# A change to a kernel

A Trainium2 kernel in raw Bass. Each change is traced through the code before it is run; then its result is given, and at the end why.

## The inputs

From the reference program:

~~~python
kernel_name = 'mk_decoder_preln_d2_seqx_r8_d6f03a'
~~~

The reference program's inputs, by name, type and shape:

~~~text
x: float32 [32, 56, 128]
ctx_1024: float32 [32, 1500, 128]
L0_attn_Wq: float32 [128, 128]
L0_attn_Wk: float32 [128, 128]
L0_attn_Wv: float32 [128, 128]
L0_attn_rel_table: float32 [255, 16]
L0_attn_gamma: float32 [128]
L0_attn_beta: float32 [128]
L0_xattn_Wq: float32 [128, 1024]
L0_xattn_bq: float32 [1024]
L0_xattn_Wk: float32 [128, 1024]
L0_xattn_bk: float32 [1024]
L0_xattn_Wv: float32 [128, 1024]
L0_xattn_bv: float32 [1024]
L0_xattn_Wo: float32 [1024, 128]
L0_xattn_bo: float32 [128]
L0_ffn_Wg: float32 [128, 8]
L0_ffn_W1: float32 [8, 128, 512]
L0_ffn_b1: float32 [8, 512]
L0_ffn_W2: float32 [8, 512, 128]
L0_ffn_b2: float32 [8, 128]
L1_attn_k1: float32 [16, 128]
L1_attn_k2: float32 [16, 128]
L1_attn_k3: float32 [16, 128]
L1_attn_a1: float32 [16, 64, 1]
L1_attn_a2: float32 [16, 64, 1]
L1_attn_b1: float32 [16, 64, 1]
L1_attn_b2: float32 [16, 64, 1]
L1_attn_c: float32 [16, 64, 1]
L1_attn_value_weight: float32 [16, 128, 64]
L1_attn_output_weight: float32 [16, 128, 64]
L1_xattn_Wq: float32 [128, 128]
L1_xattn_Wk: float32 [128, 128]
L1_xattn_Wv: float32 [128, 128]
L1_xattn_Wo: float32 [128, 128]
L1_ffn_shared_gate: float32 [256, 128]
L1_ffn_shared_up: float32 [256, 128]
L1_ffn_shared_down: float32 [128, 256]
L1_ffn_gate_w: float32 [8, 128, 256]
L1_ffn_up_w: float32 [8, 128, 256]
L1_ffn_down_w: float32 [8, 256, 128]
L1_ffn_router_w: float32 [8, 128]
L1_ffn_routing_bias: float32 [8]
~~~

## The kernel

This version passes the check below. Parts that the changes do not touch are left out, as marked.

~~~python
import numpy as np
import concourse.bass as bass
from contextlib import ExitStack
from concourse import mybir
ALU = mybir.AluOpType
ACT = mybir.ActivationFunctionType
F32 = mybir.dt.float32
BF16 = mybir.dt.bfloat16
F16 = mybir.dt.float16
AX = mybir.AxisListType.X
B, S, D, H = 32, 56, 128, 16
NT = 16
# ... lines 13 to 20 left out
    def wait_ge(self, sem, n):
        if self.had.get(id(sem), 0) < n:
            self.had[id(sem)] = n
            self.e.wait_ge(sem, n)
class Signal:
    def __init__(self, sem, base, step):
        self.sem, self.base, self.step = sem, base, step
    def __call__(self, n):
        return self.sem, self.base + self.step * n
class Stage:
    def __init__(self, **parts):
        self.parts = parts
    def run(self, engine, e, w):
        if engine in self.parts:
            self.parts[engine](e, w)
def decoder(nc, a, out):
    with ExitStack() as ctx:
# ... lines 38 to 46 left out
        ps = ctx.enter_context(nc.psum_tensor("ps", [128, 8, 512], F32))
# ... lines 48 to 79 left out
        def ln_scale(e, w, k, t):
# ... lines 81 to 84 left out
            e.tensor_scalar(xn[:, n % 4, :], XR[:, t, :], mv[:, t, 0:1], rs[:, t:t + 1],
                            ALU.subtract, ALU.mult).then_inc(ln_x.sem, 1)
# ... lines 87 to 104 left out
        def final_pe(e, w, k, t, free, banks=(7, 7)):
            if t:
                ln_turn(e, w, k, t - 1, banks[(t - 1) % 2], free)
            if t == NT - 1:
                ln_turn(e, w, k, t, banks[t % 2], free)
        def final_act(e, w, k, t, banks=(7, 7)):
            if t:
                ln_copy(e, w, k, t - 1, banks[(t - 1) % 2])
            if t == NT - 1:
                ln_copy(e, w, k, t, banks[t % 2])
        free = [None] * 8
# ... lines 116 to 128 left out
        def l0_attn():
# ... lines 130 to 153 left out
            doubled, v_mm, v_cp = signal("doubled", 8), signal("v_mm", 8), signal("v_cp", 8)
# ... lines 155 to 181 left out
            def pe(e, w):
# ... lines 183 to 196 left out
                def project(n):
                    w.wait_ge(*w_in(3))
                    w.wait_ge(*ln_out(4 * n + 4))
                    sl = slice(512 * n, 512 * n + 512)
                    for bk, wt, mm, cp in ((2, wq, q_mm, q_cp), (3, wk, k_mm, k_cp)):
                        if free[bk]:
                            w.wait_ge(*free[bk])
                        e.matmul(ps[:, bk, :], wt, xT[:, sl], start=True, stop=True).then_inc(mm.sem, 1)
                        free[bk] = cp(n + 1)
                    for v in (2 * n, 2 * n + 1):
                        bk = 4 + v % 4
                        w.wait_ge(*doubled(v + 1))
                        if free[bk]:
                            w.wait_ge(*free[bk])
                        for i in range(4):
                            m = e.matmul(ps[0:112, bk, 128 * i:128 * i + 128],
                                         xd[:, v % 2, i].rearrange("p f s -> p (f s)"), wv, start=True, stop=True)
                        m.then_inc(v_mm.sem, 1)
                        free[bk] = v_cp(v + 1)
                for n in range(5):
                    if n < 4:
                        for t in range(4 * n, 4 * n + 4):
                            final_pe(e, w, 0, t, free, (0, 1))
# ... lines 220 to 229 left out
                    if n:
                        project(n - 1)
                scores(0)
                for t in range(NT + 5):
                    if t + 1 < NT:
                        scores(t + 1)
                    if t == 1:
                        w.wait_ge(*v_cp(8))
# ... lines 238 to 272 left out
                    if t == NT + 1:
                        stages[1].parts["front_pe"](e, w)
            def dve(e, w):
                for n in range(6):
# ... lines 277 to 287 left out
                    if n >= 2:
                        w.wait_ge(*par_in(1))
                        for v in (2 * n - 4, 2 * n - 3):
                            w.wait_ge(*v_mm(v + 1))
                            e.tensor_tensor(Vb[0:112, 4 * v:4 * v + 4, :, 0:16],
                                            ps[0:112, 4 + v % 4, :].rearrange("p (b c n) -> p b c n", b=4, c=8),
                                            pm[0:112].rearrange("p (c n) -> p c n", c=8).unsqueeze(1)
                                            .broadcast_to([112, 4, 8, 16]), ALU.mult).then_inc(v_cp.sem, 1)
                for t in range(NT + 5):
                    v = t - 3
                    if 0 <= v < NT:
# ... lines 299 to 304 left out
                        e.tensor_tensor(o[:, v % 2, :].rearrange("p (c j d) -> p c j d", c=8, j=2),
                                        pv[:, :, 0:16].rearrange("p c (j d) -> p c j d", j=2),
                                        rc[:, v % 2].unsqueeze(3).broadcast_to([128, 8, 2, 8]), ALU.mult).then_inc(divided.sem, 1)
# ... lines 308 to 329 left out
                    if t == 2:
                        stages[1].parts["prep_dve"](e, w)
# ... lines 332 to 334 left out
                    if 0 <= v < NT:
# ... lines 336 to 338 left out
                        e.tensor_scalar(y[:, v % 2, :], o[:, v % 2, :], mv[:, v, 0:1], rs[:, v:v + 1],
                                        ALU.subtract, ALU.mult).then_inc(post_y.sem, 1)
                    if t >= 5:
                        ln_scale(e, w, 1, t - 5)
                    if t == NT + 2:
                        stages[1].parts["front_dve"](e, w)
            def act(e, w):
                for n in range(5):
                    if n < 4:
                        for t in range(4 * n, 4 * n + 4):
                            final_act(e, w, 0, t, (0, 1))
# ... lines 350 to 356 left out
                for t in range(NT + 5):
# ... lines 358 to 375 left out
                    if t == NT + 2:
                        stages[1].parts["front_act"](e, w)
            def pool(e, w):
                def heads(t):
# ... lines 380 to 384 left out
                    e.tensor_tensor(Km[:, t % 2], k.unsqueeze(2).broadcast_to([128, 2, 8, 56]),
                                    hm.unsqueeze(1).unsqueeze(3).broadcast_to([128, 2, 8, 56]), ALU.mult).then_inc(heads_p.sem, 1)
# ... lines 387 to 403 left out
                for t in range(NT + 5):
# ... lines 405 to 412 left out
                    if t == NT:
                        stages[1].parts["prep_pool"](e, w)
                    if 0 <= v < NT:
                        w.wait_ge(*gb_in(2))
                        w.wait_ge(*post_y(v + 1))
                        e.tensor_tensor(y[:, v % 2, :], y[:, v % 2, :], gam, ALU.mult).then_inc(post_g.sem, 1)
# ... lines 419 to 424 left out
        def l0_xattn():
# ... lines 426 to 454 left out
            v_mm, v_cp = signal("v_mm", B), signal("v_cp", B)
# ... lines 456 to 466 left out
            def prep_dve(e, w):
                w.wait_ge(*xw_in(len(loads)))
                e.tensor_scalar(mskb, msk, 8.0, None, ALU.mult).then_inc(consts.sem, 1)
# ... lines 470 to 487 left out
            def pe_values(e, w, t):
                wr = wv.rearrange("p (c r d) -> p r c d", c=8, r=2)
                for b in range(2):
# ... lines 491 to 495 left out
                    free[V_BANK + b] = v_cp(2 * t + b + 1)
            def front_pe(e, w):
# ... lines 498 to 508 left out
            def pe(e, w):
# ... lines 510 to 534 left out
                def apply(t):
                    w.wait_ge(*v_cp(2 * t + 2))
# ... lines 537 to 548 left out
                def project(t):
                    w.wait_ge(*free[O_BANK])
                    for c in range(8):
                        w.wait_ge(*c_cp(2 * t + c // 4 + 1))
                        m = e.matmul(ps[:, O_BANK, 0:128], CT[:, c, :], wo[:, c, :], start=(c == 0), stop=(c == 7))
                    m.then_inc(projected.sem, 1)
                    free[O_BANK] = joined(t + 1)
                for t in range(NT + 2):
# ... lines 557 to 566 left out
                    if 1 <= t <= NT:
                        project(t - 1)
# ... lines 569 to 586 left out
            def front_dve(e, w):
                dve_queries(e, w, 0)
                dve_keys(e, w, 0)
            def dve(e, w):
                queries, keys = (lambda t, f=f: f(e, w, t) for f in (dve_queries, dve_keys))
                for t in range(NT + 2):
# ... lines 593 to 621 left out
                    if t == NT:
                        stages[2].parts["prep_dve"](e, w)
            def act_values(e, w, t):
                if t >= 2:
                    w.wait_ge(*applied(2 * t - 2))
                for b in range(2):
                    w.wait_ge(*v_mm(2 * t + b + 1))
                    e.copy(V[0:120, t % 2, b, :], ps[0:120, V_BANK + b, :]).then_inc(v_cp.sem, 1)
# ... lines 630 to 657 left out
            def pool(e, w):
# ... lines 659 to 661 left out
                for t in range(NT + 1):
                    if t < NT:
# ... lines 664 to 666 left out
                        e.tensor_tensor(Ei, Ei, rc[:, i].rearrange("p c r -> p (c r)").unsqueeze(2).broadcast_to([128, 16, 56]),
                                        ALU.mult).then_inc(divided.sem, 1)
                    if t >= 1:
                        ln_power(e, w, 2, t - 1)
            return Stage(load=load, prep_pool=prep_pool, prep_dve=prep_dve, front_pe=front_pe, front_dve=front_dve,
                         front_act=front_act, pe=pe, dve=dve, act=act, pool=pool,
                         end=lambda: [ln_t(48), ln_x(48), ln_out(48), ln_inv(48)])
        def one_hot(e, w, cur, M, t1, t8, rev, best, c):
# ... lines 675 to 679 left out
            e.tensor_tensor(t8, t8, rev.unsqueeze(1).broadcast_to([128, NT, 8]), ALU.mult).then_inc(best.sem, 1)
# ... lines 681 to 685 left out
        def top1(e, w, L, M, t1, t8, L2, rev, best):
            one_hot(e, w, L, M, t1, t8, rev, best, 0)
            e.tensor_scalar(t8, M, -3e38, None, ALU.mult).then_inc(best.sem, 1)
# ... lines 689 to 695 left out
        def experts(xT, order, nchunk, up, down, bias, gate, W, final, due, mid_pe, mid_dve, chores):
# ... lines 697 to 714 left out
            dense = lambda v: v.rearrange("p (b s) -> p b s", b=8)
            def used(j):
                n, i = divmod(j, ne)
                return summed(n * (ne - 1) + i) if i else scaled(j + 1)
            def turn_weights(e, w):
                w.wait_ge(*weighed(1))
                w.wait_ge(*free[6])
                e.transpose(ps[:, 6, 0:128], W, ident[:, :]).then_inc(w_turn.sem, 1)
                free[6] = w_cp(1)
            def copy_weights(e, w):
                w.wait_ge(*w_turn(1))
                e.tensor_copy(wT, ps[:, 6, 0:128]).then_inc(w_cp.sem, 1)
            def sp(e, w):
                w.wait_ge(*w_cp(1))
                e.dma_start(wd.rearrange("x (t p) -> (x t) p", t=NT), wT).then_inc(wd_out.sem, 16)
                w.wait_ge(*wd_out(1))
                for n in range(4):
                    for g in range(4):
                        if n:
                            w.wait_ge(*scaled((n - 1) * ne + lead + 2 * g + 2))
                        e.dma_start(WB[:, 2 * g:2 * g + 2, :], wd[2 * g:2 * g + 2, 512 * n:512 * n + 512]
                                    .unsqueeze(0).broadcast_to([128, 2, 512])).then_inc(wb_in[g].sem, 16)
                    if n == 1 and final:
                        stages[3].parts["load_rest"](e, w)
                    if n and not final:
                        store(e, w, n - 1)
                if not final:
                    store(e, w, 3)
            def store(e, w, n):
                ov = out.rearrange("(t h) s d -> h s t d", h=2)
                w.wait_ge(*acc_add(n + 1))
                for h in range(2):
                    e.dma_start(ov[h][:, 4 * n:4 * n + 4, :], XR[64 * h:64 * h + S, 4 * n:4 * n + 4, :]).then_inc(stored.sem, 16)
            def pe(e, w):
                def turn(n):
                    w.wait_ge(*free[6])
                    w.wait_ge(*summed((n + 1) * (ne - 1)))
                    for i in range(4):
                        m = e.transpose(ps[:, 6, 128 * i:128 * i + 128], acc[:, n % 2, 128 * i:128 * i + 128], ident[:, :])
                    m.then_inc(acc_turn.sem, 1)
                    free[6] = acc_add(n + 1)
                nb = 0
                for k in range(K + 1):
                    if k < K:
                        n, i = divmod(k, ne)
                        x = order[i]
                        rhs = real(xT[:, 512 * n:512 * n + 512])
                        for c in range(nchunk):
                            for wt in ([gate, up] if gate else [up]):
                                bk = nb % 4
                                nb += 1
                                if free[bk]:
                                    w.wait_ge(*free[bk])
                                e.matmul(ps[:, bk, 0:448], wt(x, c), rhs, start=True, stop=True).then_inc(up_mm.sem, 1)
                                free[bk] = (hidden if gate and wt is up else gated)(nchunk * k + c + 1)
                    mid_pe(e, w, k)
                    if k >= 1:
                        j = k - 1
                        n, i = divmod(j, ne)
                        x = order[i]
                        bk = 4 + j % 2
                        w.wait_ge(*(hidden if gate else gated)(nchunk * (j + 1)))
                        if free[bk]:
                            w.wait_ge(*free[bk])
                        for c in range(nchunk):
                            m = e.matmul(ps[:, bk, 0:448], down(x, c), hT[:, j % 2, c, :], start=(c == 0), stop=(c == nchunk - 1))
                        m.then_inc(down_mm.sem, 1)
                        free[bk] = y_cp(j + 1)
                        if n and i == 2:
                            turn(n - 1)
                        if n and final and i in (5, 6):
                            for t in range(2):
                                final_pe(e, w, 3, 4 * (n - 1) + 2 * (i - 5) + t, free, (7, 7))
                if final:
                    stages[3].parts["front_pe"](e, w, 0)
                turn(3)
                if final:
# ... lines 792 to 797 stand in the diff
                    if k < K:
                        x = order[k % ne]
                        for c in range(nchunk):
                            if gate:
                                if nchunk * k + c >= 2:
                                    w.wait_ge(*hidden(nchunk * k + c - 1))
                                w.wait_ge(*up_mm(nb + 1))
                                e.activation(sg[:, c % 2, :], ps[:, nb % 4, 0:448], ACT.Silu, bias=0.0, scale=1.0) \
                                    .then_inc(gated.sem, 1)
                                nb += 2
                            else:
                                if k >= 2:
                                    w.wait_ge(*down_mm(k - 1))
                                w.wait_ge(*up_mm(nb + 1))
                                e.activation(hT[:, k % 2, c, :], ps[:, nb % 4, 0:448], ACT.Gelu, bias=bias(x, c), scale=1.0) \
                                    .then_inc(gated.sem, 1)
                                nb += 1
                    if k >= 1:
                        j = k - 1
                        n, i = divmod(j, ne)
                        if j >= NY:
                            w.wait_ge(*used(j - NY))
                        w.wait_ge(*down_mm(j + 1))
                        if gate:
                            e.copy(Y[:, j % NY, :], ps[:, 4 + j % 2, 0:448]).then_inc(y_cp.sem, 1)
                        else:
                            e.activation(Y[:, j % NY, :], ps[:, 4 + j % 2, 0:448], ACT.Identity, bias=bias(order[i], None),
                                         scale=1.0).then_inc(y_cp.sem, 1)
                        if n and final and i in (5, 6):
                            for t in range(2):
                                final_act(e, w, 3, 4 * (n - 1) + 2 * (i - 5) + t, (7, 7))
                    if k in chores["act"]:
                        stages[3].parts["chore_act"](e, w, chores["act"][k])
                if final:
# ... lines 832 to 838 stand in the diff
                    n, i = divmod(j, ne)
                    x = order[i]
                    y = dense(Y[:, j % NY, :])
                    o = y if i else real(acc[:, n % 2, :])
                    if i == 0:
                        w.wait_ge(*acc_zero(1))
                        if n >= 2:
                            w.wait_ge(*acc_turn(n - 1))
                    w.wait_ge(*y_cp(j + 1))
                    if x < 8:
                        w.wait_ge(*wb_in[x // 2](n + 1))
                        e.tensor_tensor(o, y, real(WB[:, x, :]), ALU.mult).then_inc(scaled.sem, 1)
                    else:
                        e.tensor_copy(o, y).then_inc(scaled.sem, 1)
                def add(j):
                    n, i = divmod(j, ne)
                    if i:
                        o = real(acc[:, n % 2, :])
                        w.wait_ge(*scaled(j + 1))
                        if i > 1:
                            w.wait_ge(*summed(n * (ne - 1) + i - 1))
                        e.tensor_tensor(o, o, dense(Y[:, j % NY, :]), ALU.add).then_inc(summed.sem, 1)
                    if n and i == 2:
                        rows(n - 1)
                def rows(n):
                    r = XR[:, 4 * n:4 * n + 4, :]
                    w.wait_ge(*acc_turn(n + 1))
                    e.tensor_tensor(r, ps[:, 6, :].rearrange("p (t n) -> p t n", t=4), r, ALU.add).then_inc(acc_add.sem, 1)
                    if final:
# ... lines 868 to 875 stand in the diff
                        if k >= 2:
                            w.wait_ge(*down_mm(k - 1))
                        for c in range(nchunk):
                            i = nchunk * k + c
                            w.wait_ge(*gated(i + 1))
                            w.wait_ge(*up_mm(2 * i + 2))
                            e.tensor_tensor(hT[:, k % 2, c, :], ps[:, (2 * i + 1) % 4, 0:448], sg[:, c % 2, :], ALU.mult) \
                                .then_inc(hidden.sem, 1)
                    mid_dve(e, w, k)
                    while done < min(due(k), K):
                        weigh(done)
                        if done:
                            add(done - 1)
                        done += 1
                    if k in chores["dve"]:
                        stages[3].parts["chore_dve"](e, w, chores["dve"][k])
                add(K - 1)
                rows(3)
            def pool(e, w):
                e.memset(acc, 0.0).then_inc(acc_zero.sem, 1)
                if final:
                    for t in range(NT):
                        ln_power(e, w, 3, t)
            return pe, dve, act, pool, sp, turn_weights, copy_weights, weighed, [acc_add(4), scaled(K), y_cp(K)]
        def l0_ffn():
            wg = mem(8)
            w1 = mem(8 * 512).rearrange("p (e f) -> p e f", e=8)
            w2 = mem(8 * 512).rearrange("p (e c n) -> p e c n", e=8, c=4)
            b1 = mem(32).rearrange("p (e c) -> p e c", e=8)
            b2 = mem(8)
            rev = mem(8)
            val = mem(1)
            tri = mem(128)
            trib, oneb = mem(128, BF16), mem(128, BF16)
            Mb = [mem(128, BF16).rearrange("p (t e) -> p t e", t=NT) for _ in range(2)]
            L, G, L2, t8, M1, M2, K1, K2 = small8(8)
            W = mem(128)
            t1, t2, t3 = mem(NT), mem(NT), mem(NT)
            xT = XT[0]
            p = "L0_ffn_"
            loads = [(wg, a[p + "Wg"]), (w1, a[p + "W1"].rearrange("e d f -> d e f")),
                     (w2, a[p + "W2"].rearrange("e (c f) d -> f e c d", c=4)),
                     (b1, a[p + "b1"].rearrange("e f c -> f e c")), (b2, a[p + "b2"]),
                     (rev, a["c_rev"]), (val, a["c_valid"]), (tri, a["c_tristrict"])]
            f0_in = signal("f0_in", len(loads), 16)
            ones_set, tri_cast = signal("ones_set", 1), signal("tri_cast", 1)
            routed, logits = signal("routed", 1), signal("logits", 1)
            gates, gate_exp, best, picked = signal("gates", 5), signal("gate_exp", 1), signal("best", 12), signal("picked", 2)
            counted, kept = signal("counted", 2), signal("kept", 5)
            weigh = signal("weigh", 6)
            def count(e, w):
                w.wait_ge(*ones_set(1))
                w.wait_ge(*tri_cast(1))
                w.wait_ge(*picked(2))
                for k in range(2):
                    bk = 6 + k
                    cnt = ps[:, bk, 0:128].rearrange("p (t e) -> p t e", t=NT)
                    w.wait_ge(*free[bk])
                    e.matmul(cnt, trib, Mb[k], start=True, stop=False, skip_group_check=True)
                    for t in range(NT - 1):
                        m = e.matmul(cnt[:, t + 1:NT, :], oneb, Mb[k][:, t:t + 1, :].broadcast_to([128, NT - 1 - t, 8]),
                                     start=False, stop=(k == 0 and t == NT - 2), skip_group_check=True)
                    if k == 1:
                        for t in range(NT):
                            m = e.matmul(cnt, oneb, Mb[0][:, t:t + 1, :].broadcast_to([128, NT, 8]), start=False,
                                         stop=(t == NT - 1), skip_group_check=True)
                    m.then_inc(counted.sem, 1)
                    free[bk] = kept((1, 3)[k])
            def mid_pe(e, w, k):
                if k == 1:
                    count(e, w)
                if k == 2:
                    turn_weights(e, w)
            x_pe, x_dve, x_act, x_pool, x_sp, turn_weights, copy_weights, weighed, _ = experts(
                xT, range(8), 4, lambda x, c: w1[:, x, 128 * c:128 * c + 128], lambda x, c: w2[:, x, c, :],
                lambda x, c: b2[:, x:x + 1] if c is None else b1[:, x, c:c + 1], None, W, True, lambda k: k, mid_pe,
# ... lines 952 to 957 left out
            def prep_dve(e, w):
                w.wait_ge(*f0_in(len(loads)))
                e.tensor_copy(trib, tri).then_inc(tri_cast.sem, 1)
# ... lines 961 to 969 left out
            def dve(e, w):
# ... lines 971 to 982 left out
                e.tensor_tensor(G, G, b8(t2), ALU.mult).then_inc(gates.sem, 1)
                top1(e, w, L, M1, t1, t8, L2, rev, best)
                one_hot(e, w, L2, M2, t1, t8, rev, best, 7)
                for k in range(2):
                    e.tensor_scalar(Mb[k], (M1, M2)[k], val, None, ALU.mult).then_inc(picked.sem, 1)
                for k in range(2):
# ... lines 989 to 992 left out
                    e.tensor_tensor((K1, K2)[k], (K1, K2)[k], (M1, M2)[k], ALU.mult).then_inc(kept.sem, 1)
# ... lines 994 to 997 left out
                e.tensor_tensor(t8, t8, G, ALU.mult).then_inc(weigh.sem, 1)
# ... lines 999 to 1005 left out
                e.tensor_tensor(G, G, b8(t3), ALU.mult).then_inc(weigh.sem, 1)
                w.wait_ge(*weigh(6))
                e.tensor_tensor(W.rearrange("p (e t) -> p t e", e=8), G, K1, ALU.mult).then_inc(weighed.sem, 1)
# ... lines 1009 to 1018 left out
        def l1_attn():
# ... lines 1020 to 1022 left out
            tri = mem(128)
# ... lines 1024 to 1028 left out
            U, O = spare[:, 0:2], spare[:, 2:4]
            Vs = mem(2 * 1024).rearrange("p (i n) -> p i n", i=2)
# ... lines 1031 to 1035 left out
            loads = [(vw, a[p + "value_weight"]), (ow, a[p + "output_weight"]), (k3, a[p + "k123"]),
                     (tri, a["c_tri"]), (nv, a["c_n"])]
# ... lines 1038 to 1041 left out
            z_mm, v_mm, z_step, z_exp, v_cp, u_mul = (signal(n, c) for n, c in (("z_mm", 2), ("v_mm", 16), ("z_step", 6),
                                                                             ("z_exp", 2), ("v_cp", 16), ("u_mul", 16)))
            runz_mm = signal("runz_mm", 2)
            run_mm, d_step, o_mul, o2_mul, o_add = (signal(n, c) for n, c in (("run_mm", 16), ("d_step", 12), ("o_mul", 16),
                                                                         ("o2_mul", 16), ("o_add", 16)))
            turned, o_cp, projected, joined = signal("turned", 32), signal("o_cp", 32), signal("projected", 16), signal("joined", 16)
            h16 = lambda v: v.rearrange("p (h k) -> p h k", h=16)
            wide = lambda v: v.unsqueeze(2).broadcast_to([128, 16, 64])
# ... lines 1050 to 1059 left out
            def chore_dve(e, w, i):
# ... lines 1061 to 1064 left out
                if part == 0:
                    w.wait_ge(*a1_in(len(loads)))
                    w.wait_ge(*a2_in(3 + 2 * r))
                    e.scalar_tensor_tensor(ar, A_, nv, ar, ALU.mult, ALU.add).then_inc(angle.sem, 1)
                    w.wait_ge(*angle(5 * r + 1))
                    e.tensor_scalar(ai, ar, 1.0 / TWO_PI, 12582912.0, ALU.mult, ALU.add).then_inc(angle.sem, 1)
                    w.wait_ge(*angle(5 * r + 2))
                    e.tensor_scalar(ai, ai, 12582912.0, None, ALU.subtract).then_inc(angle.sem, 1)
                elif part == 1:
                    w.wait_ge(*angle(5 * r + 3))
                    e.scalar_tensor_tensor(ar, ai, -6.28125, ar, ALU.mult, ALU.add).then_inc(angle.sem, 1)
                    w.wait_ge(*angle(5 * r + 4))
                    e.scalar_tensor_tensor(ar, ai, -(TWO_PI - 6.28125), ar, ALU.mult, ALU.add).then_inc(angle.sem, 1)
                    w.wait_ge(*angle(5 * r + 5))
                    e.tensor_scalar(ar, ar, 3.1415925, -3.1415925, ALU.min, ALU.max).then_inc(p2_clip.sem, 1)
                else:
                    w.wait_ge(*sine(r + 1))
                    e.tensor_tensor(ar, ar, C_, ALU.mult).then_inc(total.sem, 1)
                    w.wait_ge(*total(2 * r + 1))
                    e.tensor_reduce(Pk, h16(ar), AX, ALU.add).then_inc(total.sem, 1)
                    if r:
                        w.wait_ge(*total(4))
                        e.tensor_scalar(P2, P2, 20.0, -20.0, ALU.min, ALU.max).then_inc(p2_clip.sem, 1)
            def chore_act(e, w, i):
                r, part = divmod(i, 3)
                if r < 2 and part == 1:
                    w.wait_ge(*p2_clip(r + 1))
                    e.activation(ar, ar, ACT.Sin, bias=0.0, scale=1.0).then_inc(sine.sem, 1)
            Z_BANK, X_BANK = 2, 7
            F_BANKS = (3, 5)
            def factors(e, w, t):
                g, i = divmod(t, 8)
                bk = F_BANKS[g]
                w.wait_ge(*ln_out(48 + t + 1))
                if i == 0 and free[bk]:
                    w.wait_ge(*free[bk])
                m = e.matmul(ps[:, bk, 48 * i:48 * i + 48], xT[:, 128 * t:128 * t + 128], k3, start=True, stop=True)
                if i == 7:
                    m.then_inc(z_mm.sem, 1)
                    free[bk] = z_step(3 * g + 2)
            def project(e, w, t):
                lhs = xT[:, 128 * t:128 * t + 128]
                w.wait_ge(*ln_out(48 + t + 1))
                for bk in range(2):
                    if free[bk]:
                        w.wait_ge(*free[bk])
                    m = e.matmul(ps[:, bk, :], lhs, vw[:, 512 * bk:512 * bk + 512], start=True, stop=True)
                m.then_inc(v_mm.sem, 1)
                free[0] = free[1] = v_cp(t + 1)
            def clip(e, w, g):
                zs = ps[:, F_BANKS[g], 0:384].rearrange("p (t k) -> p t k", t=8)
                zg = z[:, 8 * g:8 * g + 8]
                w.wait_ge(*z_mm(g + 1))
                e.tensor_tensor(zg[:, :, 0:16], zs[:, :, 0:16], P1.unsqueeze(1).broadcast_to([128, 8, 16]), ALU.add) \
                    .then_inc(z_step.sem, 1)
                e.tensor_scalar(zg[:, :, 16:48], zs[:, :, 16:48], 20.0, -20.0, ALU.min, ALU.max).then_inc(z_step.sem, 1)
                w.wait_ge(*z_step(3 * g + 1))
                e.tensor_scalar(zg[:, :, 0:16], zg[:, :, 0:16], 20.0, -20.0, ALU.min, ALU.max).then_inc(z_step.sem, 1)
            def exponent(e, w, g):
                w.wait_ge(*z_step(3 * g + 3))
                e.activation(z[:, 8 * g:8 * g + 8], z[:, 8 * g:8 * g + 8], ACT.Exp, bias=0.0, scale=1.0).then_inc(z_exp.sem, 1)
            def values_out(e, w, t):
                if t >= 2:
                    w.wait_ge(*u_mul(t - 1))
                    w.wait_ge(*o2_mul(t - 1))
                w.wait_ge(*v_mm(t + 1))
                e.copy(Vs[:, t % 2].rearrange("p (b n) -> p b n", b=2), ps[:, 0:2, :]).then_inc(v_cp.sem, 1)
            def denominators(e, w, g):
                zg = z[:, 8 * g:8 * g + 8]
                dg = den[:, 8 * g:8 * g + 8]
                diag, more = zg[:, :, 16:32], zg[:, :, 32:48]
                s = 6 * g
                w.wait_ge(*z_exp(g + 1))
                w.wait_ge(*p2_exp(1))
                e.tensor_tensor(more, more, P2.unsqueeze(1).broadcast_to([128, 8, 16]), ALU.mult).then_inc(d_step.sem, 1)
                w.wait_ge(*d_step(s + 1))
                w.wait_ge(*runz_mm(g + 1))
                e.tensor_tensor(dg, ps[:, Z_BANK, 128 * g:128 * g + 128].rearrange("p (t n) -> p t n", t=8), more, ALU.mult) \
                    .then_inc(d_step.sem, 1)
                w.wait_ge(*d_step(s + 2))
                e.tensor_tensor(dg, dg, diag, ALU.add).then_inc(d_step.sem, 1)
                w.wait_ge(*d_step(s + 3))
                e.reciprocal(dg, dg).then_inc(d_step.sem, 1)
# ... lines 1148 to 1162 stand in the diff
                    e.activation(P2, P2, ACT.Exp, bias=0.0, scale=1.0).then_inc(p2_exp.sem, 1)
                else:
# ... lines 1165 to 1183 stand in the diff
                        if free[5 + hf]:
                            w.wait_ge(*free[5 + hf])
                        for c in range(4):
                            k = 4 * hf + c
                            m = e.transpose(ps[:, 5 + hf, 128 * c:128 * c + 128], O[:, t % 2, 128 * k:128 * k + 128], ident[:, :])
                        m.then_inc(turned.sem, 1)
                        free[5 + hf] = o_cp(2 * t + hf + 1)
                def output(t):
                    w.wait_ge(*free[X_BANK])
                    for c in range(8):
                        w.wait_ge(*o_cp(2 * t + c // 4 + 1))
# ... lines 1195 to 1211 stand in the diff
                    if 2 <= t <= NT + 1:
                        turn(t - 2)
                    if 3 <= t <= NT + 2:
                        output(t - 3)
            def dve(e, w):
# ... lines 1217 to 1228 stand in the diff
                    if 0 <= u < NT:
                        if u >= 2:
                            w.wait_ge(*turned(2 * u - 2))
                        w.wait_ge(*run_mm(u + 1))
                        w.wait_ge(*d_step(6 * (u // 8) + 6))
                        e.tensor_tensor(h16(O[:, u % 2]), ps[:, 3:5, :].rearrange("p b (h k) -> p (b h) k", h=8),
                                        wide(z[:, u, 32:48]), ALU.mult).then_inc(o_mul.sem, 1)
                        w.wait_ge(*o_mul(u + 1))
                        w.wait_ge(*o2_mul(u + 1))
                        e.tensor_tensor(O[:, u % 2], O[:, u % 2], O2, ALU.add).then_inc(o_add.sem, 1)
                    u = t - 3
                    if 0 <= u < NT:
                        w.wait_ge(*projected(u + 1))
                        e.tensor_tensor(XR[:, u, :], ps[:, X_BANK, 0:128], XR[:, u, :], ALU.add).then_inc(joined.sem, 1)
                        w.wait_ge(*joined(u + 1))
                        ln_stats(e, w, 4, u)
                    stages[4].parts["early_dve"](e, w, t)
                    if t == 1:
                        clip(e, w, 1)
                    if t == 4:
                        denominators(e, w, 1)
            def act(e, w):
                for t in range(1, NT + 4):
                    if t < NT:
                        values_out(e, w, t)
                    if t == 3:
                        exponent(e, w, 1)
                    stages[4].parts["early_act"](e, w, t, ("keys", "values"))
                    if t >= 4:
                        ln_copy(e, w, 4, t - 4, X_BANK)
                    u = t - 2
                    if 0 <= u < NT:
                        if u >= 2:
                            w.wait_ge(*projected(u - 1))
                        for hf in range(2):
                            w.wait_ge(*turned(2 * u + hf + 1))
                            e.copy(OT[:, u % 2, 4 * hf:4 * hf + 4, :], ps[:, 5 + hf, :].rearrange("p (c n) -> p c n", c=4)) \
                                .then_inc(o_cp.sem, 1)
                    stages[4].parts["early_act"](e, w, t, ("high",))
            def pool(e, w):
                between = stages[4].parts["between"]
                for t in range(NT + 3):
                    stages[4].parts["early_pool"](e, w, t, ("total",))
                    if t < NT:
                        w.wait_ge(*v_cp(t + 1))
                        w.wait_ge(*d_step(6 * (t // 8) + 6))
                        if t:
                            w.wait_ge(*o_add(t))
                        e.tensor_tensor(h16(O2), h16(Vs[:, t % 2]), wide(z[:, t, 16:32]), ALU.mult).then_inc(o2_mul.sem, 1)
                        between.append(o2_mul(t + 1))
                    if t >= 3:
                        ln_power(e, w, 4, t - 3)
                        between.append(ln_inv(64 + t - 3 + 1))
                    if t < 4:
                        stages[4].parts["chore_pool"](e, w, t)
                    stages[4].parts["early_pool"](e, w, t, ("sine", "low"))
            def sp(e, w):
                stages[4].parts["early_sp"](e, w)
            return Stage(load=load, load_rest=load_rest, front_pe=front_pe, front_dve=front_dve, front_act=front_act,
                         chore_dve=chore_dve, chore_act=chore_act, sp=sp, pe=pe, dve=dve, act=act, pool=pool,
                         end=lambda: [ln_t(80), ln_x(80), ln_out(80), ln_inv(80)])
        def l1_xattn():
            wq, wqr, wk, wv, wo = (mem(128) for _ in range(5))
            hm = mem(2)
            cos, sin = mem(SK), mem(SK)
            cq, sq = mem(64), mem(64)
            C = mem(3 * SK).rearrange("p (i k) -> p i k", i=3)
            slots = lambda n: mem(n * 4 * SK, BF16).rearrange("p (i g k) -> p i g k", i=n, g=4)
            values_of = lambda n: mem(n * NK * 136).rearrange("p (i t g n) -> p i t g n", i=n, t=NK, g=8)
            KSa, Va = slots(3), values_of(2)
            T0, T1 = (mem(n * 500).rearrange("p (i k) -> p i k", i=n) for n in (2, 3))
            T2 = mem(500)
            Kh, Kl = mem(SK, BF16), mem(SK, BF16)
            Q = XT[1]
            QS = mem(4 * TP, BF16).rearrange("p (g n) -> p g n", g=4)
# ... lines 1304 to 1343 left out
            v_mm, v_cp = signal("xv_mm", 3 * B), signal("xv_cp", 3 * B)
# ... lines 1345 to 1475 left out
            def stack(e, dst, parts, i, landed):
                u, k = divmod(i, 3)
                r = 64 * u + 16 * k
                e.dma_start(dst[r:r + 16], parts[k].rearrange("(i u g) n -> u i g n", u=2, g=4)[u]).then_inc(landed.sem, 16)
# ... lines 1480 to 1517 left out
            def sp(e, w):
# ... lines 1519 to 1522 left out
                for step in order():
                    if step == ("score", B - 2, 0):
# ... lines 1525 to 1529 left out
                        stages[5].run("load", e, w)
# ... lines 1531 to 1535 left out
            def pe_step(e, w, step):
# ... lines 1537 to 1554 left out
                elif kind == "values":
# ... lines 1556 to 1563 left out
                    free[b1] = v_cp(3 * b + q + 1)
# ... lines 1565 to 1602 left out
                elif kind == "apply":
# ... lines 1604 to 1607 left out
                    w.wait_ge(*v_cp(3 * b + kt // 4 + 1))
# ... lines 1609 to 1647 left out
            def dve_step(e, w, step):
                kind, b = step[:2]
                b1 = at.get(step)
                if kind == "query":
# ... lines 1652 to 1656 left out
                    e.tensor_tensor(v8(Q[:, sl]), v8(ps[:, b1[0], :]), bc(cq), ALU.mult).then_inc(q_step.sem, 1)
                    if n:
                        w.wait_ge(*q_step(3 * n))
                    e.tensor_tensor(v8(Qt), v8(ps[:, b1[1], :]), bc(sq), ALU.mult).then_inc(q_step.sem, 1)
# ... lines 1661 to 1670 left out
                elif kind in ("blend", "cosine"):
# ... lines 1672 to 1677 left out
                    e.tensor_tensor(T1[:, n % 3, :], T0[:, n % 2, :], cos[:, 500 * ch:500 * ch + 500], ALU.mult) \
# ... lines 1679 to 1703 left out
                elif kind == "fold":
# ... lines 1705 to 1711 left out
                    for j in range(2):
                        m = e.tensor_tensor(yv[:, :, :, j, :], v[:, :, j, :, 8 * j:8 * j + 8],
                                            R[0:56, :, j, :].unsqueeze(3).broadcast_to([56, 2, 4, 8]), ALU.mult)
# ... lines 1715 to 1730 left out
            def act_step(e, w, step):
# ... lines 1732 to 1746 left out
                elif kind == "values":
# ... lines 1748 to 1752 left out
                    e.copy(V[b % 3][0:KT, 4 * q:4 * q + 4, :, 0:16],
                           ps[0:KT, b1, :].rearrange("p (k g n) -> p k g n", k=4, g=8)).then_inc(v_cp.sem, 1)
# ... lines 1755 to 1794 left out
            def pool_step(e, w, step):
                kind, b = step[:2]
                if kind in ("blend", "sine"):
# ... lines 1798 to 1806 left out
                    for u in range(2):
                        r = 64 * u
                        e.tensor_tensor(T2[r:r + 64, :], T0[64 - r:128 - r, n % 2, :], sin[64 - r:128 - r, sl], ALU.mult) \
# ... lines 1810 to 1821 left out
                elif kind == "mask":
# ... lines 1823 to 1826 left out
                    e.tensor_tensor(Q0[:, b % 3], QS[:, :, 64 * b:64 * b + 56].unsqueeze(2).broadcast_to([128, 4, 2, 56]),
                                    hm.unsqueeze(1).unsqueeze(3).broadcast_to([128, 4, 2, 56]), ALU.mult).then_inc(masked.sem, 1)
# ... lines 1829 to 1844 left out
        def l1_ffn():
# ... lines 1846 to 1869 left out
            def mid_dve(e, w, k):
                if k == 0:
                    one_hot(e, w, L2, M2, t1, t8, rev, best, 7)
                if k == 1:
                    e.tensor_tensor(t8, M1, M2, ALU.add).then_inc(weigh.sem, 1)
                    w.wait_ge(*weigh(1))
                    e.tensor_tensor(L, L, t8, ALU.mult).then_inc(weigh.sem, 1)
# ... lines 1877 to 1881 left out
                    e.tensor_tensor(W.rearrange("p (e t) -> p t e", e=8), L, t1.unsqueeze(2).broadcast_to([128, NT, 8]),
                                    ALU.mult).then_inc(weighed.sem, 1)
# ... lines 1884 to 1919 left out
        stages = []
        for k, f in enumerate((l0_attn, l0_xattn, l0_ffn, l1_attn, l1_xattn, l1_ffn)):
            place.update(used=642 if k == 5 else 0, low=k % 2 == 0 or k == 5)
            stages.append(f())
        def program(engine, e, w):
            for k, s in enumerate(stages):
                if k:
                    for mark in stages[k - 1].parts["end"]():
                        w.wait_ge(*mark)
                if k + 1 < 5 and engine != "dve" and (k or engine != "pool"):
                    stages[k + 1].run("load" if engine == "sp" else "prep_" + engine, e, w)
                s.run(engine, e, w)
        def on_sync(e):
            w = Waits(e)
            first_sp(e, w)
            stages[0].run("load", e, w)
            program("sp", e, w)
            for mark in stages[5].parts["end"]():
# ... lines 1938 to 1948 left out
        def on_gpsimd(e):
            w = Waits(e)
            first_pool(e, w)
            stages[0].run("prep_pool", e, w)
# ... lines 1953 to 2036 left out
~~~

## The check

Each version is built for the chip and then run in the instruction-level simulator with its race detector on. The run must end, and the outputs must be finite and agree with the reference within bounds. A version can fail by a data race, a semaphore race, a deadlock, NaN or inf, wrong values, a read of memory that it has not written, or a refusal by the build. The simulator fills memory that was never written with NaN and refuses most reads of bytes that still belong to an earlier tile.

## Change 1, to the kernel above

~~~diff
--- before.py
+++ after.py
@@ -792,6 +792,8 @@
                     stages[3].parts["front_pe"](e, w, 1)
                     for t in range(4):
                         final_pe(e, w, 3, 12 + t, free, (2, 7))
+                        if t in (1, 2):
+                            stages[3].parts["front_pe"](e, w, t + 1)
             def act(e, w):
                 nb = 0
                 for k in range(K + 1):
@@ -832,7 +834,7 @@
                     stages[3].parts["front_act"](e, w, 0)
                     for t in range(4):
                         final_act(e, w, 3, 12 + t, (2, 7))
-                        if t == 1:
+                        if t == 0:
                             stages[3].parts["front_act"](e, w, 1)
             def dve(e, w):
                 def weigh(j):
@@ -868,8 +870,8 @@
                         w.wait_ge(*acc_add(n + 1))
                         for t in range(4):
                             final_dve(e, w, 3, 4 * n + t)
-                            if n == 3 and t == 0:
-                                stages[3].parts["front_dve"](e, w)
+                            if n == 3 and t in (0, 2):
+                                stages[3].parts["front_dve"](e, w, t // 2)
                 done = 0
                 for k in range(K + 1):
                     if k < K and gate:
@@ -1148,15 +1150,43 @@
                 w.wait_ge(*d_step(s + 4))
                 e.tensor_tensor(diag, diag, dg, ALU.mult).then_inc(d_step.sem, 1)
                 e.tensor_tensor(more, more, dg, ALU.mult).then_inc(d_step.sem, 1)
+            def run_factors(e, w, g):
+                w.wait_ge(*free[Z_BANK])
+                w.wait_ge(*z_exp(g + 1))
+                e.matmul(ps[:, Z_BANK, 128 * g:128 * g + 128], tri, z[:, 8 * g:8 * g + 8, 0:16], start=True, stop=True) \
+                    .then_inc(runz_mm.sem, 1)
+                free[Z_BANK] = d_step(6 * g + 2)
+            def running(e, w, t):
+                w.wait_ge(*u_mul(t + 1))
+                for hf in range(2):
+                    w.wait_ge(*free[3 + hf])
+                    m = e.matmul(ps[:, 3 + hf, :], tri, U[:, t % 2, 512 * hf:512 * hf + 512], start=True, stop=True)
+                m.then_inc(run_mm.sem, 1)
+                free[3] = free[4] = o_mul(t + 1)
+            def weight(e, w, t):
+                if t >= 2:
+                    w.wait_ge(*run_mm(t - 1))
+                w.wait_ge(*v_cp(t + 1))
+                w.wait_ge(*z_exp(t // 8 + 1))
+                e.tensor_tensor(h16(U[:, t % 2]), h16(Vs[:, t % 2]), wide(z[:, t, 0:16]), ALU.mult).then_inc(u_mul.sem, 1)
             def front_pe(e, w, i):
                 if i == 0:
                     w.wait_ge(*a1_in(len(loads)))
-                for t in range(6 * i, 6 + 2 * i):
-                    factors(e, w, t)
+                if i < 2:
+                    for t in range(6 * i, 6 + 2 * i):
+                        factors(e, w, t)
                 if i == 1:
                     project(e, w, 0)
-            def front_dve(e, w):
-                clip(e, w, 0)
+                if i == 2:
+                    run_factors(e, w, 0)
+                    project(e, w, 1)
+                if i == 3:
+                    running(e, w, 0)
+            def front_dve(e, w, i):
+                if i == 0:
+                    clip(e, w, 0)
+                else:
+                    weight(e, w, 0)
             def front_act(e, w, i):
                 if i == 0:
                     w.wait_ge(*p2_clip(3))
@@ -1165,19 +1195,6 @@
                     exponent(e, w, 0)
                     values_out(e, w, 0)
             def pe(e, w):
-                def run_factors(g):
-                    w.wait_ge(*free[Z_BANK])
-                    w.wait_ge(*z_exp(g + 1))
-                    e.matmul(ps[:, Z_BANK, 128 * g:128 * g + 128], tri, z[:, 8 * g:8 * g + 8, 0:16], start=True, stop=True) \
-                        .then_inc(runz_mm.sem, 1)
-                    free[Z_BANK] = d_step(6 * g + 2)
-                def running(t):
-                    w.wait_ge(*u_mul(t + 1))
-                    for hf in range(2):
-                        w.wait_ge(*free[3 + hf])
-                        m = e.matmul(ps[:, 3 + hf, :], tri, U[:, t % 2, 512 * hf:512 * hf + 512], start=True, stop=True)
-                    m.then_inc(run_mm.sem, 1)
-                    free[3] = free[4] = o_mul(t + 1)
                 def turn(t):
                     w.wait_ge(*o_add(t + 1))
                     for hf in range(2):
@@ -1195,17 +1212,15 @@
                         m = e.matmul(ps[:, X_BANK, 0:128], OT[:, t % 2, c, :], ow[:, c, :], start=(c == 0), stop=(c == 7))
                     m.then_inc(projected.sem, 1)
                     free[X_BANK] = joined(t + 1)
-                run_factors(0)
-                for t in range(1, NT + 4):
+                for i in range(8, NT):
+                    factors(e, w, i)
+                for t in range(2, NT + 4):
                     if t == 4:
-                        run_factors(1)
+                        run_factors(e, w, 1)
                     if t < NT:
                         project(e, w, t)
                     if t <= NT:
-                        running(t - 1)
-                    if t == 1:
-                        for i in range(8, NT):
-                            factors(e, w, i)
+                        running(e, w, t - 1)
                     stages[4].parts["early_pe"](e, w, t)
                     if t >= 4:
                         ln_turn(e, w, 4, t - 4, X_BANK, free)
@@ -1217,12 +1232,8 @@
                 for t in range(NT + 4):
                     if t >= 4:
                         ln_scale(e, w, 4, t - 4)
-                    if t < NT:
-                        if t >= 2:
-                            w.wait_ge(*run_mm(t - 1))
-                        w.wait_ge(*v_cp(t + 1))
-                        w.wait_ge(*z_exp(t // 8 + 1))
-                        e.tensor_tensor(h16(U[:, t % 2]), h16(Vs[:, t % 2]), wide(z[:, t, 0:16]), ALU.mult).then_inc(u_mul.sem, 1)
+                    if 1 <= t < NT:
+                        weight(e, w, t)
                     if t == 0:
                         denominators(e, w, 0)
                     u = t - 1
~~~

### Trace

1. The hunks, in order.
   - PE tail of `experts` when `final`: after `final_pe` trips t=1 and t=2 it calls `front_pe(2)` and `front_pe(3)`.
   - ACT tail: `front_act(1)` moves from t==1 to t==0.
   - DVE `rows(3)`: `front_dve(0)` after t=0, `front_dve(1)` after t=2.
   - `l1_attn` helpers: `run_factors` (bank 2, `runz_mm`, `d_step`), `running` (banks 3 and 4, `run_mm`, `o_mul`) and `weight` (U, `u_mul`) become shared functions and enter the fronts.
   - `pe`: the local definitions go. Factors 8..15 are issued first, and the loop starts at t=2.
   - `dve`: `weight` runs only for 1 <= t < 16. `denominators(0)` stays at t==0.

2. PE tail order. `final_pe(e, w, 3, 12 + t, free, (2, 7))` calls `ln_turn` on tile t-1, with bank `banks[(t - 1) % 2]`. The trips are:
   - 12: tile 11, bank 7.
   - 13: tile 12, bank 2. Then `front_pe(2)`.
   - 14: tile 13, bank 7. Then `front_pe(3)`.
   - 15: tile 14, bank 2, and tile 15, bank 7.

   Bank 2 is therefore used by tile 12, then by the new `run_factors(0)`, then by tile 14.

3. Does ACT moving to t==0 block? After `final_act(12)`, ACT runs `exponent(0)`, which waits `z_step(3)`, and `values_out(0)`, which waits `v_mm(1)`. `z_step(3)` comes from `clip(0)` on DVE after `final_dve(12)`. That needs `z_mm(1)`, incremented with factor 7 in `front_pe(1)`, where `range(6, 8)` gives 6 and 7. `v_mm(1)` is `project(0)`, also in `front_pe(1)`. Both precede PE's trip 12 and need only ln_out up to 56. Nothing there waits for later ACT work, so this closes.

4. Does `front_pe(2)` itself start? `free[Z_BANK]` was last handed to `ln_turn` for tile 12, whose copy is `ln_copy` in `final_act(13)`. ACT reaches that after step 3. `z_exp(1)` comes from `exponent(0)`. The matmul writes bank 2, columns 0:128, and increments `runz_mm` to 1. Then `free[Z_BANK] = d_step(6 * g + 2)` makes the bank's release `d_step(2)`. `project(1)` waits `free[0]`=`v_cp(1)` (given by `values_out(0)`) and `ln_out(50)`. PE passes.

5. Does `front_pe(3)` start? `running(0)` waits `u_mul(1)`. DVE's `weight(0)` follows `final_dve(14)` and waits `v_cp(1)` and `z_exp(1)`, both reached. Banks 3 and 4: `free[3]` is `z_step(2)`, done by `clip(0)`; `free[4]` is an older `y_cp`. Both complete. `run_mm` becomes 1 and `free[3]=free[4]=o_mul(1)`. U slot 0 has no earlier matmul reader in this stage. This one closes.

6. Now trip 15: `ln_turn` of tile 14 on bank 2. Who releases the bank? `free[2]` is `d_step(2)`. The body of `ln_turn` is left out, but it receives `free` and the bank, and every printed user of a bank waits `free[bk]` first. If it did not, its transpose would overwrite bank 2 while `denominators(0)` has yet to read `ps[:, Z_BANK, 0:128]`. So the wait is taken as present: PE stops until `d_step` reaches 2.

7. Where does `d_step` get its second increment? It comes only in `denominators(0)`: `more*P2` is step 1 and the product reading Z_BANK is step 2. It is called in `l1_attn`'s `dve` under `if t == 0`. The diff adds it to no front. DVE therefore has to finish stage 2's `dve`, then pass the loop in `program`: `for mark in stages[k - 1].parts["end"](): w.wait_ge(*mark)` with k=3, before it runs `s.run`.

8. Does DVE finish stage 2? `final_dve(13..15)` contain `ln_scale` into `xn[:, n % 4, :]`. For tile 15, slot 3 was last used by tile 11, turned at trip 12; for tile 14, slot 2 by tile 10. Neither depends on the stuck turn. DVE gets to the marks.

9. Do stage 2's marks depend on tile 14 or 15 being turned? `l0_ffn`'s end is left out. `l0_xattn` prints `end=lambda: [ln_t(48), ln_x(48), ln_out(48), ln_inv(48)]` and `l1_attn` prints the same form with 80. `l0_ffn` throws away the mark list `[acc_add(4), scaled(K), y_cp(K)]` that `experts` returns, by unpacking it into `_`. The layernorm it finishes is k=3, whose last count is 64 (`ln_out(48 + t + 1)` at t=15). The marks that fit are `ln_t`, `ln_x`, `ln_out` and `ln_inv` at 64. `ln_out(64)` comes from ACT's `ln_copy` of tile 15, which follows PE's `ln_turn` of tile 15, itself queued behind tile 14.

10. The cycle then reads:
    - PE: tile 14 waits `d_step(2)`.
    - DVE: `denominators(0)` is behind the end mark `ln_out(64)`.
    - ACT: `ln_copy` of 14 and 15 is behind PE's turns.

    No other engine increments `d_step`. Before the change, `run_factors(0)` stood after PE's own end marks, so bank 2 changed owner only once tile 14 had been copied; that order is gone.

11. Remaining places. `factors` 8..15 move ahead of the t=2 loop trip and use bank 5 with `free[5]` and `ln_out`; `clip(1)` at DVE t==1 still follows. `tri` is loaded under `a1_in`, waited in `front_pe(0)` on the same queue. Operand kinds and engines are unchanged: matmuls read SBUF, and DVE's multiply reads SBUF.

12. Weighing. The moved `weight`, `running` and `project` are ordered. The fault is `run_factors(0)` taking bank 2 between tiles 12 and 14, with its release on the far side of the stage boundary. The cycle is the same on every schedule, given that the unseen end list holds the layernorm marks. If it did not, DVE would reach `denominators(0)` and the version could run. The forecast is a deadlock.

Verdict before the run: it deadlocks (chance of passing: 14 in 100).

### Result

The version deadlocked.

~~~text
DeadlockException: Deadlock detected!
simulate(): machine quiescent with 7 timeline(s) still parked — deadlock:
  Core 0: PE waits for DVE, DVE waits for PE.
  Core 0: PE is stuck at I-4261 (EventSemaphore, just before kernel.py:93): d_step (Sem206) is 0 and must be >= 2. DVE I-16000 (TensorTensor, kernel.py:1141) would add 1, but comes 2 instructions after I-15998, where DVE is stuck; 11 more instructions would add to it.
  Core 0: DVE is stuck at I-15998 (EventSemaphore, just before kernel.py:1141): ln_t (Sem105) is 62 and must be >= 64. PE I-4262 (Matmult, kernel.py:93) would add 1, but comes 1 instruction after I-4261, where PE is stuck; 33 more instructions would add to it.
  Core 0: ACT is stuck at I-19419 (TensorCopy, kernel.py:98): ln_t (Sem105) is 62 and must be >= 63. PE I-4262 (Matmult, kernel.py:93) would add 1, but comes 1 instruction after I-4261, where PE is stuck; 33 more instructions would add to it.
  Core 0: SP is stuck at I-150 (EventSemaphore, just before kernel.py:1483): ln_t (Sem105) is 62 and must be >= 64. PE I-4262 (Matmult, kernel.py:93) would add 1, but comes 1 instruction after I-4261, where PE is stuck; 33 more instructions would add to it.
  Core 0: PL is stuck at I-23325 (EventSemaphore, just before kernel.py:1288): ln_t (Sem105) is 62 and must be >= 64. PE I-4262 (Matmult, kernel.py:93) would add 1, but comes 1 instruction after I-4261, where PE is stuck; 33 more instructions would add to it.
~~~

## Trying a fix

Step 10 found the cycle: PE needs `d_step` 2 with 0 given, while DVE needs `ln_t` 64 with 62 given. Tile 14 needs a bank released inside stage 2: bank 6, last held under `acc_add(4)`. The dropped call of `early_pe` at t=1 returns too.

~~~diff
--- before.py
+++ after.py
@@ -792,5 +792,5 @@
                     stages[3].parts["front_pe"](e, w, 1)
                     for t in range(4):
-                        final_pe(e, w, 3, 12 + t, free, (2, 7))
+                        final_pe(e, w, 3, 12 + t, free, (6, 7))
                         if t in (1, 2):
                             stages[3].parts["front_pe"](e, w, t + 1)
@@ -834,5 +834,5 @@
                     stages[3].parts["front_act"](e, w, 0)
                     for t in range(4):
-                        final_act(e, w, 3, 12 + t, (2, 7))
+                        final_act(e, w, 3, 12 + t, (6, 7))
                         if t == 0:
                             stages[3].parts["front_act"](e, w, 1)
@@ -1215,4 +1215,5 @@
                 for i in range(8, NT):
                     factors(e, w, i)
+                stages[4].parts["early_pe"](e, w, 1)
                 for t in range(2, NT + 4):
                     if t == 4:
~~~

Tiles 12 and 14 now turn in bank 6 on both PE and ACT; `turn(3)` precedes them, and `rows(3)` releases the bank before any final tile. Bank 2 stays with `run_factors(0)`. The next stage takes bank 6 only in its `turn`, which waits `free[6]`. Left-out memory shared by U through `spare` is the main remaining risk. The restored call keeps its old place after factors 8..15, so it brings little danger. Chance of passing: 85 in 100.

The patched version passed the check.

The run confirms that with tiles 12 and 14 on bank 6 the program ends with right values; the patched version was not run on a chip. The bank change cures the fault and keeps every hoisted call. The `early_pe` hunk rests on left-out lines, so the printed code does not show its need. Which banks `early_pe` takes is left out too, so the claim that the next stage takes bank 6 only in its `turn` is read from the printed code alone. "before any final tile" is too wide: `rows(3)` precedes the turns of tiles 11 to 15, not those of earlier tiles.

## Why change 1 failed

The rule comes from the code: a bank's release must not lie behind a wait that only its next user, or work queued behind that user, can meet. Before the change, `run_factors(0)` ran in stage 3's `pe`, after the last final turns, so bank 2 changed owner only then.

The waits are instructions of the program, so a chip would hang too; the Trainium skill's page on debugging hangs lists unsatisfiable semaphore waits as a cause. Not run on one.

The trace in hindsight. The forecast was right. Steps 6, 7, 9 and 10 decided it: tile 14's wait, the sole source of `d_step(2)`, the stage marks, the cycle.

One detail is imprecise. Step 10 says DVE sits "behind the end mark `ln_out(64)`"; the message shows it stuck at `ln_t`. PE raises `ln_t` directly, so the cycle is PE and DVE alone, and ACT's copy is a bystander.

Step 6 assumed the wait inside the left-out `ln_turn`, and step 9 guessed the left-out end list of `l0_ffn`. The result bears out both: PE stops at `d_step`, and a layernorm mark at 64 exists. Step 8's claim that DVE reaches the marks is confirmed as well.

Step 1 notes that the loop starts at t=2, but not that the call of `early_pe` at t=1 goes with it. The patched version restores that call.

To carry over. When work from a later stage is hoisted between two uses of one PSUM bank, find which instruction releases the bank to the second use, and check that it does not stand behind any wait, such as one on a stage-end mark, that needs the second use or work queued behind it.
